# A change to a kernel

A Trainium2 kernel in Tile for eight cores. Each change is traced through the code before it is run; then its result is given, and at the end why.

## The inputs

From the reference program:

~~~python
kernel_name = 'mk_adj_preln_d1_adj_768_a9e594'
def setup_float32(seed: int = 0):
    np.random.seed(seed)
    _w = jnp.asarray
    def _rec_inputs():
        import jax
        import jax.numpy as jnp
        _gk = jax.random.key(0)
        x = -0.0004039 + 1 * jax.random.normal(jax.random.fold_in(_gk, 1), (128, 64, 768), jnp.float32)
        _a = jax.random.bernoulli(jax.random.fold_in(_gk, 2), 0.0625, (128, 64, 64))
        _a = jnp.logical_or(_a, jnp.swapaxes(_a, -1, -2))
        _a = jnp.logical_or(_a, jnp.eye(64, dtype=bool))
        _af = _a.astype(jnp.float32)
        adj = _af
        return x, adj
    x, adj = _rec_inputs()
    def _L0_gnn_setup():
        import jax, jax.numpy as jnp
        import numpy as np
        B, S, H, L = (32, 512, 768, 2)
        def _layer_norm(z, a, b, eps=0.001):
            mu = jnp.mean(z, axis=-1, keepdims=True)
            sigma = jnp.std(z, axis=-1, keepdims=True, ddof=1)
            return (z - mu) / (sigma + eps) * a + b
        key = jax.random.key(0)
        ks = jax.random.split(key, 6)
        hidden_state = jax.random.normal(ks[0], (B, S, H), dtype=jnp.float32)
        adjacency_matrix = (jax.random.uniform(ks[1], (B, S, S)) < 0.2).astype(jnp.float32)
        W_left = 0.05 * jax.random.normal(ks[2], (L, H, H), dtype=jnp.float32)
        W_right = 0.05 * jax.random.normal(ks[3], (L, H, H), dtype=jnp.float32)
        W_lin = 0.05 * jax.random.normal(ks[4], (L, H, H), dtype=jnp.float32)
        b_lin = jnp.zeros((L, H), dtype=jnp.float32)
        ln_a = jnp.ones((L, H), dtype=jnp.float32)
        ln_b = jnp.zeros((L, H), dtype=jnp.float32)
        return {'hidden_state': hidden_state, 'adjacency_matrix': adjacency_matrix, 'W_left': W_left, 'W_right': W_right, 'W_lin': W_lin, 'b_lin': b_lin, 'ln_a': ln_a, 'ln_b': ln_b}
    _L0_gnn_all = _L0_gnn_setup()
    _L0_gnn_in = {k: v for k, v in _L0_gnn_all.items() if k in ('W_left', 'W_right', 'W_lin', 'b_lin', 'ln_a', 'ln_b', )}
    del _L0_gnn_all
    return {
        "x": x,
        "adj": adj,
        "L0_gnn_W_left": _L0_gnn_in["W_left"],
        "L0_gnn_W_right": _L0_gnn_in["W_right"],
        "L0_gnn_W_lin": _L0_gnn_in["W_lin"],
        "L0_gnn_b_lin": _L0_gnn_in["b_lin"],
        "L0_gnn_ln_a": _L0_gnn_in["ln_a"],
        "L0_gnn_ln_b": _L0_gnn_in["ln_b"],
    }
def setup_inputs():
    return {k: jnp.asarray(v).astype(jnp.bfloat16) for k, v in setup_float32(0).items()}
~~~

## The kernel

This version passes the check below.

~~~python
import math
from concourse import bass, mybir
from concourse.libnrt import (
    PhysicalAddress,
    get_dma_mask_from_physical,
    logical_to_physical_core_id,
)
from concourse.masks import make_identity
BF = mybir.dt.bfloat16
F32 = mybir.dt.float32
ACT = mybir.ActivationFunctionType
ALU = mybir.AluOpType
P = 128
D = 768
KC = 6
S = 64
NT = 8
VIA_DRAM = {0, 1, 2, 3}
def input_shard_spec():
    s = ("core_a", "core_b", "hbm")
    return {"x": (s, None, None), "adj": (s, None, None)}
def kernel(tc, ins, outs):
    nc = tc.nc
    x = ins["x"][:, :, :].rearrange("b s d -> (b s) d").rearrange("(t p) d -> p t d", p=P)
    adj = ins["adj"]
    wl_d, wr_d, wn_d = (ins["L0_gnn_" + k] for k in ("W_left", "W_right", "W_lin"))
    b_d, a_d, lb_d = (ins["L0_gnn_" + k] for k in ("b_lin", "ln_a", "ln_b"))
    out_v = (
        outs[0][:, :, :]
        .rearrange("b s d -> (b s) d")
        .rearrange("(r t p) d -> p r t d", r=8, p=P)
    )
    temper = 1.0 / math.sqrt(D)
    with (
        tc.sbuf_pool(name="const", bufs=1) as cp,
        tc.sbuf_pool(name="work", bufs=2) as wp,
        tc.psum_pool(name="pbig", bufs=2) as pbig,
        tc.psum_pool(name="pq", bufs=3) as pq,
        tc.psum_pool(name="pu", bufs=1) as pu,
        tc.tile_pool(name="dram", bufs=1, space=bass.MemoryType.DRAM) as dp,
    ):
        warm = cp.tile([P, 2], F32, name="warm")
        nc.vector.memset(warm[:], 0.0)
        nc.scalar.activation(warm[:], warm[:], ACT.Exp)
        ident = cp.tile([P, P], BF, name="ident")
        make_identity(nc, ident[:])
        half = cp.tile([P, 2], F32, name="half")
        nhalf = cp.tile([P, 2], F32, name="nhalf")
        nc.gpsimd.memset(half[:], 0.5)
        nc.gpsimd.memset(nhalf[:], -0.5)
        xt = cp.tile([P, NT, D], BF, name="xt")
        wq = [cp.tile([P, 2, KC, D], BF, name=f"wq{l}") for l in range(2)]
        wt = [cp.tile([P, KC, D], BF, name=f"wt{l}") for l in range(2)]
        def load_w(dst, src):
            nc.sync.dma_start(out=dst, in_=src.rearrange("(c p) h -> p c h", p=P))
        adj_t = cp.tile([P, 4, P], BF, name="adj_t")
        adj_n = cp.tile([P, NT, S], BF, name="adj_n")
        lnrow = cp.tile([2 * KC, P], BF, name="lnrow")
        bias_bc = cp.tile([P, 2, D], BF, name="bias_bc")
        a1_bc = cp.tile([P, D], BF, name="a1_bc")
        b1_bc = cp.tile([P, D], BF, name="b1_bc")
        def bcast(ap):
            return ap.unsqueeze(0).to_broadcast([P, D])
        nc.sync.dma_start(out=xt[:, 0:2, :], in_=x[:, 0:2, :])
        load_w(wq[0][:, 0], wl_d[0])
        load_w(wq[0][:, 1], wr_d[0])
        adj_r = adj[:, :, :].rearrange("(a m) i j -> a i m j", a=2)
        adj_nr = adj[:, :, :].rearrange("(t a) j i -> a j t i", a=2)
        for a in range(2):
            nc.sync.dma_start(
                out=adj_t[a * S : (a + 1) * S].rearrange("i g (b j) -> i (g b) j", b=2),
                in_=adj_r[a],
            )
        for a in range(2):
            nc.sync.dma_start(out=adj_n[a * S : (a + 1) * S], in_=adj_nr[a])
        wn0 = wp.tile([P, KC, D], BF, name="wn", bufs=1)
        load_w(wn0[:], wn_d[0])
        nc.sync.dma_start(out=xt[:, 2:, :], in_=x[:, 2:, :])
        nc.gpsimd.dma_start(out=bias_bc[:, 0, :], in_=bcast(b_d[0]))
        nc.gpsimd.dma_start(out=lnrow[0:KC], in_=a_d[0].rearrange("(c p) -> c p", p=P))
        nc.gpsimd.dma_start(out=lnrow[KC:], in_=lb_d[0].rearrange("(c p) -> c p", p=P))
        nc.gpsimd.dma_start(out=bias_bc[:, 1, :], in_=bcast(b_d[1]))
        nc.gpsimd.dma_start(out=a1_bc[:], in_=bcast(a_d[1]))
        nc.gpsimd.dma_start(out=b1_bc[:], in_=bcast(lb_d[1]))
        NE = 4
        ets = [cp.tile([P, P], BF, name=f"et{i}") for i in range(NE)]
        hlins = [cp.tile([P, D + 1], BF, name=f"hl{i}") for i in range(4)]
        for t in ets:
            nc.gpsimd.memset(t[:], 0.0)
        for t in hlins:
            nc.gpsimd.memset(t[:, D : D + 1], 1.0)
        flip = [0]
        def evac(out, in_):
            flip[0] ^= 1
            if flip[0]:
                nc.scalar.copy(out, in_)
            else:
                nc.vector.tensor_copy(out, in_)
        def trbank(n):
            pt = pq.tile([P, 512], F32, name="q")
            return pt[:].bitcast(BF)[:, :n]
        def transpose_w(dst, src):
            for hc in range(KC):
                pt = trbank(D)
                for oc in range(KC):
                    nc.tensor.transpose(
                        pt[:, oc * P : (oc + 1) * P], src[:, oc, hc * P : (hc + 1) * P], ident[:]
                    )
                evac(dst[:, hc, :], pt)
        def first_norm(t, hT):
            mv = wp.tile([P, 2], F32, name="mv")
            st = wp.tile([P, 2, 6], F32, name="st")
            for i in range(2):
                nc.vector.bn_stats(st[:, i, :], xt[:, t, i * 384 : (i + 1) * 384])
            nc.vector.bn_aggr(mv[:], st[:])
            rs = wp.tile([P, 1], F32, name="rs")
            nm = wp.tile([P, 1], F32, name="nm")
            nc.vector.tensor_scalar_add(rs[:], mv[:, 1:2], 1e-5)
            nc.gpsimd.tensor_tensor(rs[:], rs[:], nhalf[:, :1], op=ALU.pow)
            nc.vector.scalar_tensor_tensor(
                nm[:], mv[:, 0:1], -1.0, rs[:], op0=ALU.mult, op1=ALU.mult
            )
            h = wp.tile([P, D], BF, name="n", bufs=4)
            nc.scalar.activation(h[:], xt[:, t, :], ACT.Relu, bias=nm[:], scale=rs[:])
            pt = trbank(D)
            for c in range(KC):
                nc.tensor.transpose(pt[:, c * P : (c + 1) * P], h[:, c * P : (c + 1) * P], ident[:])
            evac(hT, pt.rearrange("p (c t) -> p c t", c=KC))
        adjT = cp.tile([P, NT, S], BF, name="adjT")
        mask = cp.tile([P, NT, 2, S], BF, name="mask")
        lnT = cp.tile([P, 2 * KC], F32, name="lnT")
        def masks():
            pt = trbank(4 * P)
            for g in range(4):
                nc.tensor.transpose(pt[:, g * P : (g + 1) * P], adj_t[:, g, :], ident[:])
            nc.vector.tensor_copy(
                adjT[:].rearrange("p (a g) i -> p g a i", a=2),
                pt.rearrange("p (g a i) -> p g a i", g=4, a=2),
            )
            for b in range(2):
                r = slice(b * S, (b + 1) * S)
                nc.gpsimd.affine_select(
                    out=mask[r, :, 0, :], in_=adjT[r], pattern=[[0, NT], [-1, S]],
                    compare_op=ALU.is_ge, fill=0.0, base=0, channel_multiplier=1,
                )
                nc.gpsimd.affine_select(
                    out=mask[r, :, 1, :], in_=adj_n[r], pattern=[[0, NT], [1, S]],
                    compare_op=ALU.is_gt, fill=0.0, base=0, channel_multiplier=-1,
                )
        def lnparams():
            pt = trbank(2 * KC)
            nc.tensor.transpose(pt, lnrow[:], ident[: 2 * KC, : 2 * KC])
            nc.vector.tensor_copy(lnT[:], pt)
        cnt = {"hl": 0, "et": 0}
        def q_of(l, hT):
            q = wp.tile([P, 2 * KC, P], BF, name="q", bufs=4)
            for b in range(3):
                ps = pq.tile([P, 512], F32, name="q")
                for i in range(4):
                    s, m = divmod(b * 4 + i, KC)
                    for k in range(KC):
                        nc.tensor.matmul(
                            ps[:, i * P : (i + 1) * P],
                            wq[l][:, s, k, m * P : (m + 1) * P],
                            hT[:, k, :],
                            start=k == 0,
                            stop=k == KC - 1,
                        )
                evac(q[:, b * 4 : b * 4 + 4, :], ps[:].rearrange("p (c t) -> p c t", c=4))
            return q
        def hlin_of(l, hT):
            ps = pbig.tile([P, 2, 512], F32, name="big")
            for j in range(2):
                for k in range(KC):
                    nc.tensor.matmul(
                        ps[:, j, :384],
                        hT[:, k, :],
                        wt[l][:, k, j * 384 : (j + 1) * 384],
                        start=k == 0,
                        stop=k == KC - 1,
                    )
            ht = hlins[cnt["hl"] % 4]
            cnt["hl"] += 1
            nc.vector.tensor_tensor(
                ht[:, :D].rearrange("p (j o) -> p j o", j=2),
                ps[:, :, :384],
                bias_bc[:, l, :].rearrange("p (j o) -> p j o", j=2),
                op=ALU.add,
            )
            return ht
        def u_of(ts, hTs, qs):
            n = len(ts)
            up = pu.tile([P, 2, 2, S], F32, name="u")
            for i in range(n):
                qv = qs[i][:].rearrange("p (s c) t -> p s c t", s=2)
                for k in range(KC - 1, -1, -1):
                    for a in range(2):
                        c = slice(a * S, (a + 1) * S)
                        nc.tensor.matmul(
                            up[c, i, :, :],
                            hTs[i][:, k, c],
                            qv[:, :, k, c],
                            start=k == KC - 1,
                            stop=k == 0,
                        )
            return up
        def softmax_of(ts, up):
            n = len(ts)
            um = wp.tile([P, 2, 2, S], F32, name="um")
            nc.vector.tensor_tensor(
                um[:, :n], up[:, :n], mask[:, ts[0] : ts[0] + n], op=ALU.mult
            )
            us = wp.tile([P, 2, S], F32, name="us")
            nc.vector.tensor_tensor(us[:, :n], um[:, :n, 0, :], um[:, :n, 1, :], op=ALU.add)
            e = wp.tile([P, 2, S], BF, name="e")
            nc.scalar.activation(e[:, :n], us[:, :n], ACT.Exp, scale=temper)
            res = []
            for i in range(n):
                et = ets[cnt["et"] % NE]
                cnt["et"] += 1
                for a in range(2):
                    r = slice(a * S, (a + 1) * S)
                    nc.vector.tensor_tensor(
                        et[r, a * S : (a + 1) * S], e[r, i], adjT[r, ts[i]], op=ALU.mult
                    )
                res.append(et)
            return res
        def ctx_norm(et, hl):
            mv = wp.tile([P, 2], F32, name="mv")
            sm = wp.tile([P, 1], F32, name="sm")
            ps = pbig.tile([P, 2, 512], F32, name="big")
            st = wp.tile([P, 2, 6], F32, name="st")
            for j in (1, 0):
                nc.tensor.matmul(
                    ps[:, j, : 384 + j],
                    et[:],
                    hl[:, j * 384 : (j + 1) * 384 + j],
                    start=True,
                    stop=True,
                )
            for j in (1, 0):
                nc.vector.bn_stats(st[:, j, :], ps[:, j, :384])
            nc.vector.bn_aggr(mv[:], st[:])
            sg = wp.tile([P, 1], F32, name="sg")
            nc.gpsimd.tensor_tensor(sg[:], mv[:, 1:2], half[:, :1], op=ALU.pow)
            nc.vector.tensor_scalar(
                sm[:], ps[:, 1, 384:385], 1e-10, 1e-3, op0=ALU.add, op1=ALU.mult
            )
            nc.vector.scalar_tensor_tensor(
                sm[:], sg[:], math.sqrt(D / (D - 1)), sm[:], op0=ALU.mult, op1=ALU.add
            )
            rs = wp.tile([P, 1], F32, name="rs")
            nm = wp.tile([P, 1], F32, name="nm")
            nc.vector.reciprocal(rs[:], sm[:])
            nc.vector.scalar_tensor_tensor(
                nm[:], mv[:, 0:1], -1.0, rs[:], op0=ALU.mult, op1=ALU.mult
            )
            nt = wp.tile([P, D], BF, name="n", bufs=4)
            nc.scalar.activation(
                nt[:].rearrange("p (j o) -> p j o", j=2),
                ps[:, :, :384],
                ACT.Identity,
                bias=nm[:],
                scale=rs[:],
            )
            return nt
        def flip_norm(nts, hT2):
            for c0 in range(0, KC, 4):
                nch = min(4, KC - c0)
                pt = trbank(nch * 2 * P)
                for c in range(nch):
                    for i in range(2):
                        nc.tensor.transpose(
                            pt[:, (c * 2 + i) * P : (c * 2 + i + 1) * P],
                            nts[i][:, (c0 + c) * P : (c0 + c + 1) * P],
                            ident[:],
                        )
                for c in range(nch):
                    k = c0 + c
                    nc.scalar.activation(
                        hT2[:, k, :], pt[:, c * 2 * P : (c + 1) * 2 * P], ACT.Relu,
                        bias=lnT[:, KC + k : KC + k + 1], scale=lnT[:, k : k + 1],
                    )
        def final(t, nt):
            o = cp.tile([P, D], BF, name=f"o{t}")
            nc.vector.tensor_tensor(nt[:], nt[:], a1_bc[:], op=ALU.mult)
            nc.vector.tensor_tensor(nt[:], nt[:], b1_bc[:], op=ALU.add)
            nc.vector.scalar_tensor_tensor(
                o[:], nt[:], 0.0, xt[:, t, :], op0=ALU.max, op1=ALU.add
            )
            return o
        hT1 = [wp.tile([P, KC, 2 * P], BF, name="hT", bufs=5) for _ in range(4)]
        def view(hTs, t):
            return hTs[t // 2][:, :, (t % 2) * P : (t % 2 + 1) * P]
        for t in range(2):
            first_norm(t, view(hT1, t))
        hT2 = []
        def layer0(g):
            ts = [2 * g, 2 * g + 1]
            hs = [view(hT1, t) for t in ts]
            qs = [q_of(0, h) for h in hs]
            if g == 0:
                transpose_w(wt[0], wn0)
                masks()
                lnparams()
            up = u_of(ts, hs, qs)
            ets_ = softmax_of(ts, up)
            hls = [hlin_of(0, h) for h in hs]
            if g < 3:
                for t in ts:
                    first_norm(t + 2, view(hT1, t + 2))
            nts = [ctx_norm(ets_[i], hls[i]) for i in range(2)]
            h2 = wp.tile([P, KC, 2 * P], BF, name="hT", bufs=5)
            flip_norm(nts, h2)
            hT2.append(h2)
        for g in range(4):
            layer0(g)
            if g == 0:
                wn1 = wp.tile([P, KC, D], BF, name="wn", bufs=1)
                load_w(wq[1][:, 0], wl_d[1])
                load_w(wq[1][:, 1], wr_d[1])
                load_w(wn1[:], wn_d[1])
            if g == 1:
                transpose_w(wt[1], wn1)
        recv = []
        for t in range(NT):
            if t in VIA_DRAM:
                recv.append(dp.tile([7, P, D], BF, name=f"recv{t}"))
            else:
                recv.append(cp.tile([P, 7, D], BF, name=f"recv{t}"))
        def slot(t, r):
            return recv[t][r] if t in VIA_DRAM else recv[t][:, r, :]
        with tc.collective(
            replica_groups=[list(range(8))],
            shared_outs=[r[:] for r in recv],
            sems=NT,
        ) as cc:
            def send(t, o):
                for arm in tc.SwitchCoreId([mybir.EngineType.Pool, mybir.EngineType.SP], n=256):
                    rank = arm.logical % 8
                    root = logical_to_physical_core_id(arm.logical - rank, arm.node_id_4)
                    if rank == 0:
                        total = 0
                        for r in range(1, 8):
                            src = logical_to_physical_core_id(arm.logical + r, arm.node_id_4)
                            total += bin(get_dma_mask_from_physical(src % 128, root)).count("1")
                        nc.sync.dma_start(out=out_v[:, 0, t, :], in_=o[:])
                        cc.wait_entry_barrier(synchronizes=[recv[t][:]])
                        cc.wait_inc(cc.sems[t], total, acquire=[recv[t][:]])
                        src = recv[t][:].rearrange("r p f -> p r f") if t in VIA_DRAM else recv[t][:]
                        nc.sync.dma_start(out=out_v[:, 1:, t, :], in_=src)
                    else:
                        pa = PhysicalAddress.from_phys(root)
                        cc.remote_dma(
                            slot(t, rank - 1),
                            o[:],
                            remote_sem=cc.sems[t],
                            pid=pa.pnc,
                            routing_id=pa.rid,
                            dma_engine_mask=get_dma_mask_from_physical(int(arm) % 128, root),
                        )
            for ts in [[0, 1], [2, 3], [4, 5], [6], [7]]:
                hs = [view(hT2, t) for t in ts]
                qs = [q_of(1, h) for h in hs]
                up = u_of(ts, hs, qs)
                ets_ = softmax_of(ts, up)
                hls = [hlin_of(1, h) for h in hs]
                nts = [ctx_norm(ets_[i], hls[i]) for i in range(len(ts))]
                for i, t in enumerate(ts):
                    send(t, final(t, nts[i]))
~~~

## The check

Each version is built for the chip and then run in the instruction-level simulator with its race detector on. The run must end, and the outputs must be finite and agree with the reference within bounds. A version can fail by a data race, a semaphore race, a deadlock, NaN or inf, wrong values, a read of memory that it has not written, or a refusal by the build. The simulator fills memory that was never written with NaN and refuses most reads of bytes that still belong to an earlier tile. Tile gives a tile its slot at its first write; tiles of one tag take their slots in the order in which the code first writes them, while other ready work may be reordered; a deadlock over slots is found when the kernel is built.

## Change 1, to the kernel above

~~~diff
--- before.py
+++ after.py
@@ -63,6 +63,7 @@
             return ap.unsqueeze(0).to_broadcast([P, D])
         nc.sync.dma_start(out=xt[:, 0:2, :], in_=x[:, 0:2, :])
         load_w(wq[0][:, 0], wl_d[0])
+        nc.sync.dma_start(out=xt[:, 2:4, :], in_=x[:, 2:4, :])
         load_w(wq[0][:, 1], wr_d[0])
         adj_r = adj[:, :, :].rearrange("(a m) i j -> a i m j", a=2)
         adj_nr = adj[:, :, :].rearrange("(t a) j i -> a j t i", a=2)
@@ -71,11 +72,11 @@
                 out=adj_t[a * S : (a + 1) * S].rearrange("i g (b j) -> i (g b) j", b=2),
                 in_=adj_r[a],
             )
+        wn0 = wp.tile([P, KC, D], BF, name="wn", bufs=1)
+        load_w(wn0[:], wn_d[0])
         for a in range(2):
             nc.sync.dma_start(out=adj_n[a * S : (a + 1) * S], in_=adj_nr[a])
-        wn0 = wp.tile([P, KC, D], BF, name="wn", bufs=1)
-        load_w(wn0[:], wn_d[0])
-        nc.sync.dma_start(out=xt[:, 2:, :], in_=x[:, 2:, :])
+        nc.sync.dma_start(out=xt[:, 4:, :], in_=x[:, 4:, :])
         nc.gpsimd.dma_start(out=bias_bc[:, 0, :], in_=bcast(b_d[0]))
         nc.gpsimd.dma_start(out=lnrow[0:KC], in_=a_d[0].rearrange("(c p) -> c p", p=P))
         nc.gpsimd.dma_start(out=lnrow[KC:], in_=lb_d[0].rearrange("(c p) -> c p", p=P))
@@ -99,15 +100,15 @@
         def trbank(n):
             pt = pq.tile([P, 512], F32, name="q")
             return pt[:].bitcast(BF)[:, :n]
-        def transpose_w(dst, src):
-            for hc in range(KC):
+        def transpose_w(dst, src, rows):
+            for hc in rows:
                 pt = trbank(D)
                 for oc in range(KC):
                     nc.tensor.transpose(
                         pt[:, oc * P : (oc + 1) * P], src[:, oc, hc * P : (hc + 1) * P], ident[:]
                     )
                 evac(dst[:, hc, :], pt)
-        def first_norm(t, hT):
+        def first_norm(t):
             mv = wp.tile([P, 2], F32, name="mv")
             st = wp.tile([P, 2, 6], F32, name="st")
             for i in range(2):
@@ -122,6 +123,8 @@
             )
             h = wp.tile([P, D], BF, name="n", bufs=4)
             nc.scalar.activation(h[:], xt[:, t, :], ACT.Relu, bias=nm[:], scale=rs[:])
+            return h
+        def first_flip(h, hT):
             pt = trbank(D)
             for c in range(KC):
                 nc.tensor.transpose(pt[:, c * P : (c + 1) * P], h[:, c * P : (c + 1) * P], ident[:])
@@ -152,41 +155,45 @@
             nc.tensor.transpose(pt, lnrow[:], ident[: 2 * KC, : 2 * KC])
             nc.vector.tensor_copy(lnT[:], pt)
         cnt = {"hl": 0, "et": 0}
-        def q_of(l, hT):
-            q = wp.tile([P, 2 * KC, P], BF, name="q", bufs=4)
-            for b in range(3):
-                ps = pq.tile([P, 512], F32, name="q")
-                for i in range(4):
-                    s, m = divmod(b * 4 + i, KC)
-                    for k in range(KC):
-                        nc.tensor.matmul(
-                            ps[:, i * P : (i + 1) * P],
-                            wq[l][:, s, k, m * P : (m + 1) * P],
-                            hT[:, k, :],
-                            start=k == 0,
-                            stop=k == KC - 1,
-                        )
-                evac(q[:, b * 4 : b * 4 + 4, :], ps[:].rearrange("p (c t) -> p c t", c=4))
-            return q
-        def hlin_of(l, hT):
-            ps = pbig.tile([P, 2, 512], F32, name="big")
-            for j in range(2):
+        def q_bank(l, hT, q, b):
+            ps = pq.tile([P, 512], F32, name="q")
+            for i in range(4):
+                s, m = divmod(b * 4 + i, KC)
                 for k in range(KC):
                     nc.tensor.matmul(
-                        ps[:, j, :384],
+                        ps[:, i * P : (i + 1) * P],
+                        wq[l][:, s, k, m * P : (m + 1) * P],
                         hT[:, k, :],
-                        wt[l][:, k, j * 384 : (j + 1) * 384],
                         start=k == 0,
                         stop=k == KC - 1,
                     )
+            dst = q[:, b * 4 : b * 4 + 4, :]
+            src = ps[:].rearrange("p (c t) -> p c t", c=4)
+            if l == 0 and b == 1:
+                nc.vector.tensor_copy(dst, src)
+            else:
+                nc.scalar.copy(dst, src)
+        def hlin_half(l, hT, ps, ht, j):
+            for k in range(KC):
+                nc.tensor.matmul(
+                    ps[:, j, :384],
+                    hT[:, k, :],
+                    wt[l][:, k, j * 384 : (j + 1) * 384],
+                    start=k == 0,
+                    stop=k == KC - 1,
+                )
+            r = slice(j * 384, (j + 1) * 384)
+            nc.vector.tensor_tensor(
+                ht[:, r], ps[:, j, :384], bias_bc[:, l, r], op=ALU.add
+            )
+        def hlin_new():
             ht = hlins[cnt["hl"] % 4]
             cnt["hl"] += 1
-            nc.vector.tensor_tensor(
-                ht[:, :D].rearrange("p (j o) -> p j o", j=2),
-                ps[:, :, :384],
-                bias_bc[:, l, :].rearrange("p (j o) -> p j o", j=2),
-                op=ALU.add,
-            )
+            return pbig.tile([P, 2, 512], F32, name="big"), ht
+        def hlin_of(l, hT):
+            ps, ht = hlin_new()
+            for j in range(2):
+                hlin_half(l, hT, ps, ht, j)
             return ht
         def u_of(ts, hTs, qs):
             n = len(ts)
@@ -289,39 +296,10 @@
                 o[:], nt[:], 0.0, xt[:, t, :], op0=ALU.max, op1=ALU.add
             )
             return o
-        hT1 = [wp.tile([P, KC, 2 * P], BF, name="hT", bufs=5) for _ in range(4)]
+        hT1 = [wp.tile([P, KC, 2 * P], BF, name="hT", bufs=6) for _ in range(4)]
+        hT2 = [None] * 4
         def view(hTs, t):
             return hTs[t // 2][:, :, (t % 2) * P : (t % 2 + 1) * P]
-        for t in range(2):
-            first_norm(t, view(hT1, t))
-        hT2 = []
-        def layer0(g):
-            ts = [2 * g, 2 * g + 1]
-            hs = [view(hT1, t) for t in ts]
-            qs = [q_of(0, h) for h in hs]
-            if g == 0:
-                transpose_w(wt[0], wn0)
-                masks()
-                lnparams()
-            up = u_of(ts, hs, qs)
-            ets_ = softmax_of(ts, up)
-            hls = [hlin_of(0, h) for h in hs]
-            if g < 3:
-                for t in ts:
-                    first_norm(t + 2, view(hT1, t + 2))
-            nts = [ctx_norm(ets_[i], hls[i]) for i in range(2)]
-            h2 = wp.tile([P, KC, 2 * P], BF, name="hT", bufs=5)
-            flip_norm(nts, h2)
-            hT2.append(h2)
-        for g in range(4):
-            layer0(g)
-            if g == 0:
-                wn1 = wp.tile([P, KC, D], BF, name="wn", bufs=1)
-                load_w(wq[1][:, 0], wl_d[1])
-                load_w(wq[1][:, 1], wr_d[1])
-                load_w(wn1[:], wn_d[1])
-            if g == 1:
-                transpose_w(wt[1], wn1)
         recv = []
         for t in range(NT):
             if t in VIA_DRAM:
@@ -359,12 +337,64 @@
                             routing_id=pa.rid,
                             dma_engine_mask=get_dma_mask_from_physical(int(arm) % 128, root),
                         )
-            for ts in [[0, 1], [2, 3], [4, 5], [6], [7]]:
-                hs = [view(hT2, t) for t in ts]
-                qs = [q_of(1, h) for h in hs]
-                up = u_of(ts, hs, qs)
-                ets_ = softmax_of(ts, up)
-                hls = [hlin_of(1, h) for h in hs]
+            state = {}
+            def finish_ctx(u):
+                l, ts, hls, ets_ = state[u]
                 nts = [ctx_norm(ets_[i], hls[i]) for i in range(len(ts))]
-                for i, t in enumerate(ts):
-                    send(t, final(t, nts[i]))
+                if l == 1:
+                    for i, t in enumerate(ts):
+                        send(t, final(t, nts[i]))
+                return nts
+            units = [(0, [2 * g, 2 * g + 1]) for g in range(4)]
+            units += [(1, ts) for ts in ([0, 1], [2, 3], [4, 5], [6], [7])]
+            with tc.manual_schedule(engines={mybir.EngineType.PE}):
+                h0 = [first_norm(t) for t in range(2)]
+                for t in range(2):
+                    first_flip(h0[t], view(hT1, t))
+                for ui, (l, ts) in enumerate(units):
+                    n = len(ts)
+                    last = ui == len(units) - 1
+                    hs = [view(hT1 if l == 0 else hT2, t) for t in ts]
+                    qs = [wp.tile([P, 2 * KC, P], BF, name="q", bufs=4) for _ in ts]
+                    if ui == 0:
+                        order = [(i, b) for b in range(3) for i in range(n)]
+                    else:
+                        order = [(i, b) for i in range(n) for b in range(3)]
+                    nts = None
+                    for x_, (i, b) in enumerate(order):
+                        q_bank(l, hs[i], qs[i], b)
+                        if x_ == 0 and ui > 0:
+                            nts = finish_ctx(ui - 1)
+                        if x_ == 4 and 0 < ui <= 4:
+                            hT2[ui - 1] = wp.tile([P, KC, 2 * P], BF, name="hT", bufs=6)
+                            flip_norm(nts, hT2[ui - 1])
+                        if ui == 2:
+                            transpose_w(wt[1], wn1, [x_])
+                    if ui < 3:
+                        h0 = [first_norm(t + 2) for t in ts]
+                    if ui == 0:
+                        transpose_w(wt[0], wn0, range(KC))
+                        masks()
+                        lnparams()
+                        wn1 = wp.tile([P, KC, D], BF, name="wn", bufs=1)
+                        load_w(wn1[:], wn_d[1])
+                        load_w(wq[1][:, 0], wl_d[1])
+                        load_w(wq[1][:, 1], wr_d[1])
+                    if last:
+                        ps, ht = hlin_new()
+                        hlin_half(l, hs[0], ps, ht, 1)
+                        up = u_of(ts, hs, qs)
+                        ets_ = softmax_of(ts, up)
+                        hlin_half(l, hs[0], ps, ht, 0)
+                        hls = [ht]
+                    else:
+                        hls = [hlin_of(l, hs[0])]
+                        up = u_of(ts, hs, qs)
+                        ets_ = softmax_of(ts, up)
+                        if n > 1:
+                            hls.append(hlin_of(l, hs[1]))
+                    if ui < 3:
+                        for i, t in enumerate(ts):
+                            first_flip(h0[i], view(hT1, t + 2))
+                    state[ui] = (l, ts, hls, ets_)
+                finish_ctx(len(units) - 1)
~~~

### Trace

1. Hunks in diff order.
 - Loads: `xt` split into 0:2, 2:4 and 4:; `wn0` moved ahead of `adj_n`.
 - `transpose_w` gains `rows`; `first_norm` returns `h`, and `first_flip` does its transposes.
 - `q_of` becomes `q_bank` (PSUM tag `q`, SBUF tag `q`); `hlin_of` becomes `hlin_new` plus `hlin_half` (tag `big`, banks j=0 and 1).
 - `hT` goes from 5 to 6 buffers; `hT2` is a list of four `None`; the `layer0` loop is removed.
 - `recv` and the collective now open before layer 0.
 - A `units` loop inside `tc.manual_schedule` for PE defers context, norm and send by one unit.

2. Loads. `xt[:, 0:2]`, `xt[:, 2:4]` and `xt[:, 4:]` cover 0..7 once each. `first_norm` reads t=0,1 before the loop, 2,3 in unit 0, 4,5 in unit 1 and 6,7 in unit 2. Every byte has a writer ahead of its reader.

3. Which rows of `wt` are written, and when? Unit 0 runs `transpose_w(wt[0], wn0, range(KC))` before `hlin_of(l, hs[0])`. `wt[1]` is filled in unit 2 by `transpose_w(wt[1], wn1, [x_])`. With n=2, `order` has 6 entries, so x_ is 0..5 and equals KC rows. Its first reader is unit 4. `wn1` is bound in unit 0. Complete.

4. Tag `wn` has one slot. `wn1` is first written by `load_w(wn1[:], wn_d[1])`, in code after the 36 transposes that read `wn0`. The release needs only those transposes, which depend on `wn0`, `ident` and the `q` banks. The `wq[1]` loads follow on the same queue and are needed in unit 4. No circular wait arises.

5. `hT` first writes under PE program order: hT1[0] before the loop; hT1[1] at the end of unit 0; hT2[0] in unit 1 at x_=4; hT1[2] at the end of unit 1; hT2[1] in unit 2; hT1[3] at the end of unit 2. That is six. hT2[2] in unit 3 needs the slot of hT1[0], last read by unit 0's `u_of` and `hlin_of(l, hs[1])`, all earlier on PE. hT2[3] in unit 4 needs hT1[1], last read in unit 1. Both are free before their writers.

6. Is a `None` ever viewed? Unit 4 reads hT2[0], unit 5 hT2[1], unit 6 hT2[2], units 7 and 8 hT2[3]. `x_ == 4 and 0 < ui <= 4` fills indices 0..3 in units 1..4, and each of those has six entries. Units 7 and 8 have three entries but need no flip. The x_=0 condition still runs `finish_ctx` for units 0..7, and the trailing call does unit 8. All nine contexts occur.

7. Tag `n`, four slots. h0,h1; then h2,h3 in unit 0, flipped at its end; then unit 1's two `nts`, taking the slots of h0,h1, whose transposes preceded the loop. These are read by `flip_norm` at x_=4, then h4,h5 take the slots of h2,h3. Later pairs alternate. In layer 1 the readers and in-place writers are the vector operations of `final`, which wait for nothing later on PE.

8. PSUM size: `big` 2x2 banks, `q` 3, `u` 1, which is eight. `big` in a middle trip: x_=0 of unit 1 takes two tiles for `ctx_norm` after unit 0's two hlin tiles. The latter are released by the `nc.vector.tensor_tensor` of each half; the context tiles by `bn_stats`, the `sm` operation and the Identity activation. None of those needs a later matmul. In the last unit one `big` tile stays open across `u_of`; the next `big` writer is the final `finish_ctx`, after half 0, while unit 7's context ended at x_=0.

9. Can half 1's evacuation meet a matmul in the same bank? `ps[:, 1, :384]` begins at byte 2048 and `ps[:, 0, :384]` at byte 0, so they are separate 2 KiB banks. Each half's K group is contiguous with `start` at k=0, and the Trainium skill's PSUM page states that such a start clears bits only in that bank. No sum is lost.

10. `q_bank`: b=0..2, i=0..3 gives indices 0..11, with `divmod` by 6 giving s=0 for 0..5 and s=1 for 6..11. Four consecutive groups share a bank with disjoint columns; a later start leaves finished data intact. Unit 0 interleaves tiles over b, but each (i, b) takes its own bank tile and writes its own four q rows. SBUF `q` has four slots against two tiles per unit; a unit's tiles are read in that unit's `u_of`, so slot reuse two units later is free. Copies from PSUM to bf16 SBUF on ScalarE and VectorE are legal.

11. `hlin_half` writes `ht[:, r]` with r inside 0..767, so the memset 1.0 in column 768 remains and the row sum used by `ps[:, 1, 384:385]` is right. Counter `hl` wraps after four: unit 2 rewrites hl0 and hl1, whose readers are unit 0's context matmuls in unit 1. The same spacing holds for `ets`; units 7 and 8, with one entry each, step by one and stay at least four counts apart. Tile orders these as accesses to tracked tiles.

12. Masks and parameters: `masks()` and `lnparams()` precede unit 0's softmax; `lnT` is first read in unit 1's flip. Their loads are earlier in code.

13. Space per partition, small tiles padded to 32 bytes. Constants: 142112, with recv at 43008 and `o` at 12288 included. Work: wn 9216, n 6144, q 12288, hT 18432, um/us/e 3584, small ones 448, giving 50112. Total 192224 against about 212992. It fits.

14. Collective. Layer 0 now runs inside it, but first use of `recv` is in `send`, reached first by `finish_ctx(4)` in unit 5. Rank 0 still calls `wait_entry_barrier` and then `wait_inc(cc.sems[t], total, acquire=...)`. Each t is sent once, in order 0..7, so eight semaphores get one set of increments each. Could rank 0 stall a sender? Other ranks wait for nothing from rank 0 beyond entry, and rank 0's loads for layer 1 feed every `o`, so they precede its first wait. `recv` lives in bufs=1 pools with its own tags, so no compute tile shares its bytes. How `manual_schedule` treats a core switch is not printed; the switch names only Pool and SP, while the manual engine is PE.

15. Small tags with two buffers (`mv`, `rs`, `nm`, `st`, `sm`, `sg`): each tile's last reader is that function's own scalar or vector operation. For `first_norm`, `rs` and `nm` end at the Relu activation, which needs an `n` slot, free per step 7. No hold crosses a PE wait.

16. Weighing: no fault was found. The riskiest new access is the late first write of hT2[2] and hT2[3] into recycled `hT` slots under a fixed PE order. It is closed by `bufs=6` and by the last reads of hT1[0] and hT1[1] in units 0 and 1. Residual risk lies in the unseen interplay of the collective and the manual schedule. The forecast is a pass.

Verdict before the run: it passes the check (chance of passing: 84 in 100).

### Result

The version passed the check.

## Why change 1 passed

A near version read memory that it had not written, or went out of bounds:

~~~text
concourse.bass_interp.WorkerFailure: Worker process crashed during simulation: 1 (exit code 1), 2 (exit code 1), 3 (exit code 1), 4 (exit code 1), 5 (exit code 1), 6 (exit code 1), 7 (exit code 1), 8 (exit code 1)
Worker 1 raised RuntimeError: Attempt to read data for sbuf tensor lnT_169 (id: 32) accessed memory that's uninitialized
(The other workers' errors are in this exception's `raised`, and on stderr.)
~~~

From that version to this one:

~~~diff
--- before.py
+++ after.py
@@ -376,10 +376,9 @@
                         transpose_w(wt[0], wn0, range(KC))
                         masks()
+                        lnparams()
                         wn1 = wp.tile([P, KC, D], BF, name="wn", bufs=1)
                         load_w(wn1[:], wn_d[1])
                         load_w(wq[1][:, 0], wl_d[1])
                         load_w(wq[1][:, 1], wr_d[1])
-                    if ui == 1:
-                        lnparams()
                     if last:
                         ps, ht = hlin_new()
~~~

The easiest place to break was `lnT`. The change defers each context by one unit, so `flip_norm(nts, hT2[ui - 1])` for layer 0's first pair runs in unit 1 at `x_ == 4`, inside the `order` loop. It reads `bias=lnT[:, KC + k : KC + k + 1]` and `scale=lnT[:, k : k + 1]`. The only writer of `lnT` is `nc.vector.tensor_copy(lnT[:], pt)` in `lnparams()`. This version calls it in unit 0, right after `masks()`, so the write stands in the code before the first read, and the tracked dependency makes the activation wait.

The near version called it under `if ui == 1:`, after the same unit's `order` loop. The read was then traced first, had no earlier write to depend on, and met unwritten bytes. The message names this tensor: `lnT_169`, "accessed memory that's uninitialized". All eight workers crashed, as expected of code that every core runs. The particular activation is likely the first one in `flip_norm`, since the message does not name the instruction.

The deciding rule comes from the code's order and the message: a read depends only on a write traced before it. The old kernel was safe because `lnparams()` stood before `flip_norm` in `layer0(0)`.

The trace in hindsight. The forecast was right. Step 12 decided it: "`lnT` is first read in unit 1's flip", with `lnparams()` in unit 0, though it gave this one line and named `hT` reuse as the riskiest access. Step 15 is false in "No hold crosses a PE wait": unit 1's Relu holds `rs` and `nm` until an `n` slot is free, and the slots of h2,h3 are freed by unit 0's `first_flip` transposes on PE; these stand earlier in PE order, so no cycle forms. The sums recount: 142112 + 50112 = 192224. The pass settles for the simulator the doubt left open in steps 14 and 16, the manual schedule beside the core switch, which rested on unprinted behaviour. A chip run is not run.

To carry over. When a software-pipelining change moves a consumer into an earlier point of a later loop trip, check for each parameter tile it reads, such as `lnT`, that the one call which fills it stands before that point in code order.
